# A change to a kernel

A Trainium2 kernel in raw Bass. Each change is traced through the code before it is run; then its result is given, and at the end why.

## The inputs

From the reference program:

~~~python
kernel_name = 'mk_macaron_d1_jaxref_r4_074989'
_drawn_inputs = setup_inputs
def setup_inputs(seed: int=0):
    np.random.seed(seed)
    _w = jnp.asarray
    def _L0_attn_setup():
        import jax, jax.numpy as jnp
        import numpy as np
        B, S, D, H = (4, 512, 256, 16)
        DH = D // H
        key = jax.random.key(seed)
        ks = jax.random.split(key, 9)
        sc = 0.02
        return {'x': jax.random.normal(ks[0], (B, S, D), jnp.float32), 'WQ': jax.random.normal(ks[1], (D, D), jnp.float32) * sc, 'bQ': jax.random.normal(ks[2], (D,), jnp.float32) * sc, 'WK': jax.random.normal(ks[3], (D, D), jnp.float32) * sc, 'bK': jax.random.normal(ks[4], (D,), jnp.float32) * sc, 'WV': jax.random.normal(ks[5], (D, D), jnp.float32) * sc, 'bV': jax.random.normal(ks[6], (D,), jnp.float32) * sc, 'WO': jax.random.normal(ks[7], (DH, D), jnp.float32) * sc, 'bO': jax.random.normal(ks[8], (D,), jnp.float32) * sc}
    _L0_attn_in = _L0_attn_setup()
    def _L0_ffn_setup():
        import jax, jax.numpy as jnp
        import numpy as np
        N_EXPERTS = 16
        TOP_K = 4
        HIDDEN = 256
        INTER = 128
        B, S = (2, 256)
        key = jax.random.key(seed)
        k1, k2, k3, k4, k5 = jax.random.split(key, 5)
        return {'hidden_states': jax.random.normal(k1, (B, S, HIDDEN), dtype=jnp.float32), 'gate_w': jax.random.normal(k2, (N_EXPERTS, HIDDEN), dtype=jnp.float32) * 0.02, 'w1': jax.random.normal(k3, (N_EXPERTS, HIDDEN, INTER), dtype=jnp.float32) * 0.02, 'w3': jax.random.normal(k4, (N_EXPERTS, HIDDEN, INTER), dtype=jnp.float32) * 0.02, 'w2': jax.random.normal(k5, (N_EXPERTS, INTER, HIDDEN), dtype=jnp.float32) * 0.02}
    _L0_ffn_in = _L0_ffn_setup()
    _d = {'L0_attn_x': _L0_attn_in['x'], 'L0_attn_WQ': _L0_attn_in['WQ'], 'L0_attn_bQ': _L0_attn_in['bQ'], 'L0_attn_WK': _L0_attn_in['WK'], 'L0_attn_bK': _L0_attn_in['bK'], 'L0_attn_WV': _L0_attn_in['WV'], 'L0_attn_bV': _L0_attn_in['bV'], 'L0_attn_WO': _L0_attn_in['WO'], 'L0_attn_bO': _L0_attn_in['bO'], 'L0_ffn_gate_w': _L0_ffn_in['gate_w'], 'L0_ffn_w1': _L0_ffn_in['w1'], 'L0_ffn_w3': _L0_ffn_in['w3'], 'L0_ffn_w2': _L0_ffn_in['w2']}
    _x0 = _d['L0_attn_x']
    _d['L0_attn_x'] = jax.random.normal(jax.random.fold_in(jax.random.key(seed), 1), (4, 1024, 256), dtype=_x0.dtype)
    del _x0
    return _d
def setup_inputs(seed=0):
    import zlib
    import numpy as np
    out = dict(_drawn_inputs(seed))
    spreads = {}
    factors = {'L0_attn_WQ': 8.0,
     'L0_attn_bQ': 8.0,
     'L0_attn_WK': 8.0,
     'L0_attn_bK': 8.0,
     'L0_attn_WV': 6.879,
     'L0_attn_bV': 8.0,
     'L0_attn_WO': 5.379,
     'L0_ffn_gate_w': 8.0,
     'L0_ffn_w1': 8.0,
     'L0_ffn_w3': 8.0,
     'L0_ffn_w2': 8.0}
    for name, (base, spread) in spreads.items():
        noise = np.random.default_rng([zlib.crc32(name.encode()), seed]).standard_normal(out[name].shape)
        drawn = base * np.exp(spread * noise) if base else spread * noise
        out[name] = jnp.asarray(drawn.astype(out[name].dtype))
    for name, factor in factors.items():
        out[name] = (out[name] * factor).astype(out[name].dtype)
    return out
~~~

## The kernel

This version passes the check below. Parts that the changes do not touch are left out, as marked.

~~~python
from contextlib import ExitStack
import concourse.bass as bass
from concourse import mybir
F32 = mybir.dt.float32
F32R = mybir.dt.float32r
BF16 = mybir.dt.bfloat16
U32 = mybir.dt.uint32
I32 = mybir.dt.int32
ALU = mybir.AluOpType
ACT = mybir.ActivationFunctionType
AX = mybir.AxisListType
P = 128
B, S, D = 4, 1024, 256
TOKENS = B * S
TILES = TOKENS // P
KT = D // P
CHUNK_TILES = 4
CHUNK = CHUNK_TILES * P
CHUNKS = TOKENS // CHUNK
E, TOP_K, INTER = 16, 4, 128
# ... lines 21 to 23 left out
BT = 8
BLOCKS = TILES // BT
SLOT_TILES = BT * TOP_K + E - 1
PAIRS = (SLOT_TILES + 1) // 2
# ... lines 28 to 40 stand in the diff
QT = S // P
HALF = 512
# ... lines 43 to 48 left out
class Steps:
    def __init__(self, eng, sem):
        self.eng, self.sem, self.n, self.base = eng, sem, 0, 0
    def then(self, ins, alone=False):
        ins.then_inc(self.sem, 1)
        self.n += 1
        self.eng.wait_ge(self.sem, self.base + self.n)
# ... lines 56 to 58 left out
class ChunkMoments:
    def __init__(self, nc, ctx):
        def sb(n, shape):
            return ctx.enter_context(nc.sbuf_tensor(f"chunk_{n}", shape, F32))
# ... lines 63 to 76 left out
        steps.then(ins, alone=True)
# ... lines 78 to 93 left out
class Norm:
    def __init__(self, nc, ctx, name, ready):
        def sb(n, shape, dt):
            return ctx.enter_context(nc.sbuf_tensor(f"{name}_{n}", shape, dt, side="right"))
        def sem(n):
            return ctx.enter_context(nc.semaphore(f"{name}_{n}"))
        self.ready, self.mv, self.rstd = ready, ready.mv, ready.rstd
        self.xn = sb("xn", [P, CHUNK_TILES, D], F32)
# ... lines 102 to 104 left out
        self.turned = ctx.enter_context(nc.psum_tensor(f"{name}_turned", [P, 2, HALF], F32))
# ... lines 106 to 113 left out
    def vector_apply(self, dve, x_res, c, tiles):
        for j in tiles:
            dve.tensor_scalar(self.xn[:, j, :].rearrange("p (a d) -> p a d", a=1),
                              x_res[:, bass.ds(c * CHUNK_TILES + j, 1), :],
                              self.mv[:, j, 0:1], self.rstd[:, j:j + 1],
                              ALU.subtract, ALU.mult).then_inc(self.xn_ready, 1)
# ... lines 120 to 127 left out
    def scalar_copy(self, act, j, k):
        act.wait_ge(self.turned_ready, k * CHUNK_TILES + j + 1)
        act.activation(self.xt[:, :, j * P:(j + 1) * P],
                       self.turned[:, j % 2, 0:KT * P].rearrange("p (h t) -> p h t", h=KT),
                       ACT.Copy).then_inc(self.xt_ready, 1)
    def scalar_hi(self, act, k, par):
        act.wait_ge(self.xt_ready, (k + 1) * CHUNK_TILES + 2)
        act.activation(self.xt_hi[:, bass.ds(par, 1), :, :], self.xt[:, :, :].rearrange("p (a h) t -> p a h t", a=1),
                       ACT.Copy).then_inc(self.hi_ready, 1)
    def vector_lo(self, dve, k, par):
        dve.wait_ge(self.hi_ready, k + 1)
        dve.tensor_tensor(self.xt_lo[:, bass.ds(par, 1), :, :], self.xt[:, :, :].rearrange("p (a h) t -> p a h t", a=1),
                          self.xt_hi[:, bass.ds(par, 1), :, :].bitcast(F32), ALU.subtract).then_inc(self.lo_ready, 1)
def three_passes(pe, out, a_hi, a_lo, b_hi, b_lo, first, last):
    pe.matmul(out, a_hi, b_hi, start=first, stop=False)
    pe.matmul(out, a_lo, b_hi, start=False, stop=False)
    return pe.matmul(out, a_hi, b_lo, start=False, stop=last)
class Moments:
    def __init__(self, nc, ctx):
        def sb(n, shape):
            return ctx.enter_context(nc.sbuf_tensor(f"moments_{n}", shape, F32))
# ... lines 149 to 155 left out
        self.nmr = sb("nmr", [P, 2, BT])
def tiles_of(n):
    return 1 if n % PAIRS == PAIRS - 1 and SLOT_TILES % 2 else 2
def ffn(nc, name, nth, scattered, row_gathered, gate_t, moments, chunk, x_in, x_res, ident, before_b, ones_b, gate_w, w1, w3, w2, xs_dram, ys_dram, out):
    with ExitStack() as ctx:
        def sb(n, shape, dt):
            return ctx.enter_context(nc.sbuf_tensor(f"{name}_{n}", shape, dt))
        def ps(n, shape):
            return ctx.enter_context(nc.psum_tensor(f"{name}_{n}", shape, F32))
        def sem(n):
# ... lines 166 to 178 stand in the diff
        shifted = sb("shifted", [P, BT, E], F32)
        expo = sb("expo", [P, BT, E], F32)
# ... lines 181 to 190 left out
        slot_numbers = sb("slot_numbers", [P, SLOT_TILES], F32)
        counts = sb("counts", [P, E, BT], F32)
        counted = sb("counted", [P, E + 1, BT], F32)
        n_tokens = sb("n_tokens", [P, E], F32)
        over = sb("over", [P, E, BT], F32)
# ... lines 196 to 216 stand in the diff
            head_cut = head.enter_context(nc.sbuf_tensor(f"{name}_head_cut", [P, 2, half], F32R))
        gathered = sb("gathered", [P, G_RING, TOP_K, D], F32)
# ... lines 219 to 222 left out
        gu_ps = ps("gu_ps", [P, 2, 2, GU])
        at_ps = ps("at_ps", [P, HALF])
        y_ps = ps("y_ps", [P, 2, 2, D])
# ... lines 226 to 228 left out
        gate_loaded = sem("gate_loaded")
        w_loaded = [sem(f"w_loaded{i}") for i in range(STAGES)]
# ... lines 231 to 236 stand in the diff
        veps_ready = sem("veps_ready")
        root_ready = sem("root_ready")
        rstd_ready = sem("rstd_ready")
        xn_ready = sem("xn_ready")
        turned = sem("turned")
# ... lines 242 to 255 left out
        dense_act_ready = sem("dense_act_ready")
        o_ready = sem("o_ready")
        o_added = sem("o_added")
        xs_loaded = [sem(f"xs_loaded{i}") for i in range(XS_RING)]
        xs_turned = sem("xs_turned")
        xs_hi_ready = sem("xs_hi_ready")
        xs_lo_ready = sem("xs_lo_ready")
        gu_ready = sem("gu_ready")
# ... lines 264 to 270 stand in the diff
        combined = sem("combined")
        stored = sem("stored")
        made = 1 if x_in is None else 0
        last = stored.num
# ... lines 275 to 280 stand in the diff
                offsets.append((2, e - SECOND))
            return offsets
        def slot_offsets(n):
            offsets = []
            for b, begin in ((2, SECOND - HEAD - 2), (3, THIRD)):
                if 0 <= n - begin < OFFSETS:
                    offsets.append((b, n - begin))
            return offsets
        def turned_at(b, i):
            return at_ps if b == 0 and i % 2 else f_ps
        def logits_at(b):
            return f_ps[:, 2 * P:3 * P] if b else y_ps[:, 0, 0, 0:P]
        @block.sync
        def _(sp):
            def load_weights(g):
                if g >= STAGES:
                    sp.wait_ge(w_lo_ready, g - STAGES + 1)
                for i, w in enumerate((w1, w3)):
                    for e in range(WGROUP):
                        sp.dma_start(w_stage[:, g % STAGES, e, :, i, :],
# ... lines 301 to 307 stand in the diff
            def clear(i):
                if i == 0:
                    sp.wait_ge(zero_ready, 1)
                at = xs_dram[i].rearrange("(p q) d -> p (q d)", p=P)
                zero = y[:, :, :, :].rearrange("p r j d -> p (r j d)")
                for c in range(0, ROWS // P * D, Y_RING * 2 * D):
# ... lines 314 to 320 stand in the diff
                load_x(1)
            load_weights(1)
# ... lines 323 to 334 left out
            def load_slots(n):
                b, p = n // PAIRS + 1, n % PAIRS
                if p == 0:
                    sp.wait_ge(scattered[b], 16 * BT * TOP_K * (nth + 1))
                if n >= XS_RING:
                    sp.wait_ge(xs_turned, n - XS_RING + 1)
                t = tiles_of(n)
                sp.dma_start(xs[:, n % XS_RING, 0:t, :],
                             xs_dram[(b + 1) % 2][2 * p * P:(2 * p + t) * P, :].rearrange("(j q) d -> q j d", q=P)
                             ).then_inc(xs_loaded[n % XS_RING], 16)
            def store_slots(n):
                b, p = n // PAIRS + 1, n % PAIRS
                t = tiles_of(n)
# ... lines 348 to 353 stand in the diff
                if n + XS_RING < N:
                    load_slots(n + XS_RING)
                store_slots(n)
            if out is not None:
                out_view = out.rearrange("b (j p) d -> b p j d", p=P)
                def store_out(b, first):
                    js = slice(first, first + CHUNK_TILES)
                    sp.dma_start(out_view[b][:, js, :], x_res[:, b * BT + js.start:b * BT + js.stop, :]).then_inc(stored, 16)
                sp.wait_ge(o_added, 2 * E)
                store_out(0, 0)
                for b in range(1, BLOCKS):
                    for first in range(0, BT, CHUNK_TILES):
                        sp.wait_ge(combined, TOP_K * ((b - 1) * BT + first + CHUNK_TILES))
                        store_out(b, first)
                sp.wait_ge(o_added, 4 * E)
                store_out(0, CHUNK_TILES)
                sp.wait_ge(stored, 16 * 2 * BLOCKS)
        @block.gpsimd
        def _(pool):
# ... lines 373 to 379 left out
            def square_root(b):
                pool.wait_ge(veps_ready, b + 1 - made)
                pool.tensor_tensor(root[:, :], veps[:, :], power[:, :], ALU.pow).then_inc(root_ready, 1)
            def cut_weights(g):
                pool.wait_ge(w_hi_ready, g + 1)
# ... lines 385 to 390 stand in the diff
                    pool.wait_ge(xs_turned, (b - 2) * PAIRS)
                elif x_in is not None:
                    pool.wait_ge(xs_zeroed[(b + 1) % 2], 16 * (ROWS // P // (Y_RING * 2)))
                for i in range(BT):
                    if i == ROOT_AT.get(b):
# ... lines 396 to 402 stand in the diff
                    stores = len([n for n in range(b * PAIRS) if n % Y_RING == r])
                    pool.wait_ge(y_stored[r], 16 * stores)
                for i in range(BT):
                    t = (b - 1) * BT + i
                    if t >= G_RING:
                        pool.wait_ge(combined, TOP_K * (t - G_RING + 1 + (t + 1) % 2))
                    for k in range(TOP_K):
                        pool.indirect_dma_start(gathered[:, t % G_RING, k, :], None, ys_dram[b],
                                                bass.IndirectOffsetOnAxis(index[:, b, i, k:k + 1], 0),
                                                bounds_check=SLOT_TILES * P - 1, oob_is_err=False
                                                ).then_inc(row_gathered[t % G_RING], 16)
            if x_in is not None:
# ... lines 415 to 424 stand in the diff
            pool.wait_ge(u_ready, E)
            for b in range(1, BLOCKS):
# ... lines 427 to 431 left out
        def _(act):
            def cut_weights(g):
                act.wait_ge(w_loaded[g % STAGES], 16 * w_dmas * (g // STAGES + 1))
# ... lines 435 to 449 stand in the diff
                if b * BT + i >= 2:
                    act.wait_ge(logit_ready, b * BT + i - 1)
                    if b == 0:
                        act.wait_ge(x_lo_ready, i - 1)
                act.activation(xt[:, i % 2, :, :], turned_at(b, i)[:, 0:KT * P].rearrange("p (h t) -> p h t", h=KT),
                               ACT.Copy).then_inc(xt_ready, 1)
                if b == 0:
                    act.wait_ge(xt_ready, i + 1)
                    c, j = divmod(i, CHUNK_TILES)
                    act.activation(x_hi[c][:, :, j * P:(j + 1) * P], xt[:, i % 2, :, :], ACT.Copy).then_inc(x_hi_ready, 1)
# ... lines 460 to 462 left out
            def front_take(b, o, late):
                if 4 <= o < 4 + BT // 2:
                    take_turned(b, 2 * (o - 4) + late)
# ... lines 466 to 470 left out
                    exponential(b)
            def cut_slots(n):
# ... lines 473 to 493 stand in the diff
                    act.wait_ge(y_stored[n % Y_RING], 16 * (n // Y_RING))
                elif n == 0 and x_in is not None:
                    for i in range(2):
                        act.wait_ge(xs_zeroed[i], 16 * (ROWS // P // (Y_RING * 2)))
                t = tiles_of(n)
                act.activation(y[:, n % Y_RING, 0:t, :], y_ps[:, n % 2, 0:t, :], ACT.Copy).then_inc(y_copied, 1)
# ... lines 500 to 507 stand in the diff
                    cut_weights(0)
                if i >= 1:
# ... lines 510 to 521 stand in the diff
                for b, o in head_offsets(e)[1:]:
                    front_take(b, o, 0)
                    front_make(b, o)
# ... lines 525 to 530 stand in the diff
                for b, o in slot_offsets(n):
# ... lines 532 to 546 stand in the diff
            dve.memset(ones[:, :], 1.0)
            dve.memset(counted[:, 0:1, 0:1], 0.0)
# ... lines 549 to 551 left out
            for j in range(SLOT_TILES):
# ... lines 553 to 578 left out
            def cut_dense(i):
                dve.wait_ge(x_hi_ready, i + 1)
                c, j = divmod(i, CHUNK_TILES)
                dve.tensor_tensor(x_lo[c][:, :, j * P:(j + 1) * P], xt[:, i % 2, :, :],
                                  x_hi[c][:, :, j * P:(j + 1) * P].bitcast(F32), ALU.subtract).then_inc(x_lo_ready, 1)
            def router(b):
# ... lines 585 to 591 left out
                dve.tensor_tensor(shifted[:, :, :], logit[:, :, :], top8[:, :, 0:1].broadcast_to([P, BT, E]),
                                  ALU.subtract).then_inc(shift_ready, 1)
# ... lines 594 to 608 left out
            def weigh(b):
# ... lines 610 to 614 left out
                to = score if b else dense_score
# ... lines 616 to 618 left out
            def count(b):
# ... lines 620 to 631 left out
            def place_rows(b):
# ... lines 633 to 636 left out
                dve.scalar_tensor_tensor(row[:, :, :], f_ps[:, 0:P].rearrange("p (i e) -> p i e", e=E), 1.0,
                                         base[:, :, :].rearrange("p e i -> p i e"), ALU.add, ALU.add).then_inc(prefix_taken, 1)
# ... lines 639 to 643 left out
                dve.tensor_scalar(index[:, b, :, :], row8[:, :, 0:TOP_K], 1.0, None, ALU.subtract).then_inc(index_ready, 1)
            def place_experts(b):
                steps.then(dve.tensor_tensor(
                    passed[:, :, :], tile_ends[:, 1:E + 1].rearrange("p (a e) -> p a e", a=1).broadcast_to([P, SLOT_TILES, E]),
                    slot_numbers[:, :].rearrange("p (j a) -> p j a", a=1).broadcast_to([P, SLOT_TILES, E]), ALU.is_le))
                steps.then(dve.tensor_reduce(expert_f[:, :], passed[:, :, :], AX.X, ALU.add))
                dve.tensor_scalar(expert_of[:, b % 2, :], expert_f[:, :], float(E - 1), None, ALU.min).then_inc(expert_ready, 1)
            def place_scores(b):
                shape = [P, BT, TOP_K, E]
                steps.then(dve.tensor_tensor(same[:, :, :, :], row[:, :, :].rearrange("p i (a e) -> p i a e", a=1).broadcast_to(shape),
                                             row8[:, :, 0:TOP_K].rearrange("p i (k a) -> p i k a", a=1).broadcast_to(shape),
                                             ALU.is_equal))
                steps.then(dve.tensor_tensor(same[:, :, :, :], same[:, :, :, :],
# ... lines 657 to 663 stand in the diff
            def combine(b, i, late):
                for k in range(2 * late, 2 * late + 2):
                    for j in range(2):
                        t = (b - 1) * BT + i + j
                        if k == 0:
                            dve.wait_ge(row_gathered[t % G_RING], 16 * TOP_K * (nth * (BLOCKS - 1) * BT // G_RING + t // G_RING + 1))
                        else:
                            dve.wait_ge(combined, TOP_K * ((b - 1) * BT + i) + 2 * k - 1 + j)
                        x = x_res[:, b * BT + i + j, :]
                        dve.scalar_tensor_tensor(x, gathered[:, t % G_RING, k, :], weight[:, b, i + j, k:k + 1],
                                                 x, ALU.mult, ALU.add).then_inc(combined, 1)
            def cut_slots(n):
                dve.wait_ge(xs_hi_ready, n + 1)
                w = tiles_of(n) * D
                dve.tensor_tensor(xs_lo[:, n % 2, 0:w], xt_ps[:, n % 2, 0:w], xs_hi[:, n % 2, 0:w].bitcast(F32),
                                  ALU.subtract).then_inc(xs_lo_ready, 1)
            def gate(n):
                dve.wait_ge(silu_ready, n + 1)
# ... lines 682 to 688 stand in the diff
                dve.wait_ge(dense_silu_ready, k + 1)
                dve.wait_ge(u_ready, k + 1)
                if k >= 2:
# ... lines 692 to 699 stand in the diff
                for i in range(half_tiles):
                    t = c * CHUNK_TILES + j * half_tiles + i
                    if e and i == 0:
                        dve.wait_ge(o_added, 2 * (k - 1) + j + 1)
                    ins = dve.scalar_tensor_tensor(x_res[:, t, :], y_ps[:, j, i, :], dense_score[:, t, e:e + 1],
                                                   x_res[:, t, :], ALU.mult, ALU.add)
                ins.then_inc(o_added, 1)
            if x_in is not None:
# ... lines 708 to 711 left out
                dve.tensor_copy(gate_t[:, :, :], y_ps[:, 1, 0, 0:KT * E].rearrange("p (h e) -> p h e", h=KT)).then_inc(gate_ready, 1)
# ... lines 713 to 719 left out
            for e in range(HEAD):
# ... lines 721 to 723 left out
                    choose(0)
                if e == 1:
# ... lines 726 to 731 stand in the diff
                    add_dense(e - 1, 1)
                for b, o in head_offsets(e)[1:]:
                    front(b, o)
            add_dense(HEAD - 1, 0)
            add_dense(HEAD - 1, 1)
            for n in range(-2, N + 1):
                if n + 2 < N:
# ... lines 739 to 744 stand in the diff
                    for late in range(2):
                        if n - late in COMBINE[b]:
                            combine(b, 2 * COMBINE[b].index(n - late), late)
                if n == MOMENTS_AT and chunk is not None:
                    chunk.vector_stats(dve, steps, x_res, 0, range(CHUNK_TILES))
            if chunk is not None:
                chunk.vector_rstd(dve, steps, 0)
            for e in range(TAIL + 2):
                if e < TAIL:
# ... lines 754 to 763 stand in the diff
                if i == 0 and b >= 2:
                    pe.wait_ge(prefix_taken, b - 1)
                pe.wait_ge(xn_ready, b * BT + i + 1)
                if b == 0 and i >= 2:
# ... lines 768 to 774 stand in the diff
                for h in range(KT):
                    ins = pe.matmul(logits_at(b)[:, i * E:(i + 1) * E], xt[:, i % 2, h, :], gate_t[:, h, :],
# ... lines 777 to 783 left out
            def front(b, o, late):
                i = 2 * (o - 4) + late
                if 0 < i <= BT:
# ... lines 787 to 793 stand in the diff
                if i == 0:
# ... lines 795 to 800 left out
                    if k == HEAD:
                        pe.wait_ge(xs_lo_ready, N)
                        pe.wait_ge(act_ready, N)
                        pe.wait_ge(y_copied, N)
                elif k >= 2:
                    pe.wait_ge(dense_act_ready, k - 1)
                to = (xt_ps[:, k % 2, :], gu_ps[:, k % 2, :, :].rearrange("p j c -> p (j c)"))[i]
                for h in range(KT):
                    ins = three_passes(pe, to, w_hi[:, e, h, i, :], w_lo[:, e, h, i, :], x_hi[c][:, h, :], x_lo[c][:, h, :],
                                       h == 0, h == KT - 1)
                ins.then_inc((g_ready, u_ready)[i], 1)
# ... lines 812 to 827 stand in the diff
                if n >= 2:
                    pe.wait_ge(xs_lo_ready, n - 1)
                else:
                    pe.wait_ge(dense_act_ready, HEAD)
                for j in range(tiles_of(n)):
                    for h in range(KT):
                        at = (j * KT + h) * P
                        ins = pe.transpose(xt_ps[:, n % 2, at:at + P], xs[:, n % XS_RING, j, h * P:(h + 1) * P], ident[:, :])
# ... lines 836 to 842 left out
            def up(n, of):
                pe.wait_ge(xs_lo_ready, n + 1)
                if n >= 2:
                    pe.wait_ge(act_ready, n - 1)
                for j in range(tiles_of(n)):
                    for h in range(KT):
                        at = (j * KT + h) * P
                        hi, lo = (t[:, bass.ds(of[j], 1), h, :, :].rearrange("p a i c -> p (a i c)") for t in (w_hi, w_lo))
                        ins = three_passes(pe, gu_ps[:, n % 2, j, :], xs_hi[:, n % 2, at:at + P], xs_lo[:, n % 2, at:at + P],
                                           hi, lo, h == 0, h == KT - 1)
                ins.then_inc(gu_ready, 1)
# ... lines 854 to 877 stand in the diff
            for i in range(BT):
# ... lines 879 to 882 left out
            for e in range(HEAD):
# ... lines 884 to 942 left out
def project(nc, norm, x_res, v_res, ident, weights, biases, parts, rows, done_with):
    with ExitStack() as ctx:
        def sb(n, shape, dt):
            return ctx.enter_context(nc.sbuf_tensor(f"proj_{n}", shape, dt))
        def sem(n):
            return ctx.enter_context(nc.semaphore(f"proj_{n}"))
# ... lines 949 to 973 left out
        def _(sp):
            sp.sem_clear(done_with)
            for i, w in enumerate(weights):
                sp.dma_start(w_stage[:, i, :, :], w.rearrange("(k p) n -> p k n", p=P)).then_inc(w_loaded[i], 16)
            with nc.allow_non_contiguous_dma(reason="two columns of biases"):
                for i in range(2):
                    sp.dma_start(bias_cols[:, i, :], biases[i].rearrange("(k p) -> p k", p=P)).then_inc(biases_loaded, 16)
            for i in range(2):
                sp.dma_start(bias_v[:, i, :], biases[2].rearrange("(a d) -> a d", a=1).broadcast_to([P, D])).then_inc(biases_loaded, 16)
            def store(c, load=None):
                for i in range(4):
                    if load is not None and i:
                        rows.load(sp, 0, load, range(4 * i - 4, 4 * i))
                    sp.wait_ge(third_ready, c * 4 + i + 5)
# ... lines 988 to 992 left out
            for done in stored:
                sp.wait_ge(done, 16 * (first + 1))
# ... lines 995 to 998 left out
            for done in stored:
                sp.wait_ge(done, 16 * (CHUNKS + 1))
        @block.scalar
        def _(act):
            for done in stored:
                act.sem_inc(done, 16)
            def second(c, i):
                act.wait_ge(rest_ready, c * 4 + i + 5)
                act.activation(cut[:, i, 1, :], rest[:, i, :], ACT.Copy).then_inc(second_ready, 1)
            def take(c, par, more):
                for i in range(4):
# ... lines 1010 to 1012 left out
                    act.activation(cut[:, i, 0, :], qk_ps[:, i, :], ACT.Identity,
                                   bias=bias_cols[:, i // 2, i % 2:i % 2 + 1]).then_inc(first_ready, 1)
# ... lines 1015 to 1023 left out
            def cut_weights(i):
                act.wait_ge(w_loaded[i], 16)
                act.activation(w_hi[:, i, :, :], w_stage[:, i, :, :], ACT.Copy).then_inc(w_hi_ready, 1)
# ... lines 1027 to 1038 left out
        def _(pool):
            def cut_weights(i):
                pool.wait_ge(w_hi_ready, i + 1)
                pool.tensor_tensor(w_lo[:, i, :, :], w_stage[:, i, :, :], w_hi[:, i, :, :].bitcast(F32),
                                   ALU.subtract).then_inc(w_lo_ready, 1)
# ... lines 1044 to 1060 left out
        def _(dve):
# ... lines 1062 to 1086 left out
            per, at = steps.n, steps.n
# ... lines 1088 to 1144 left out
def attention(nc, moments, x_res, v_res, ident, ident_b, mask_wide, wo, bo, rows):
    with ExitStack() as ctx:
        def sb(n, shape, dt):
            return ctx.enter_context(nc.sbuf_tensor(f"attn_{n}", shape, dt))
        def ps(n, shape):
            return ctx.enter_context(nc.psum_tensor(f"attn_{n}", shape, F32))
        def sem(n):
            return ctx.enter_context(nc.semaphore(f"attn_{n}"))
# ... lines 1153 to 1213 left out
        AHEAD = 16
        assert sum(beside_n) == len(banks)
        early = sum(beside_n[AHEAD:])
        def beside(n):
            at = sum(beside_n[AHEAD:n]) if n >= AHEAD else early + sum(beside_n[:n])
            return banks[at:at + beside_n[n]], 2 if n >= AHEAD else 1
        QUARTER = HALF // 2
# ... lines 1221 to 1226 left out
        COPY_AT, TURN_AT, INVERT_AT, OUTPUT_AT = 3, 5, 6, 10
# ... lines 1228 to 1240 left out
        def b_place(b, q, n, first=False):
            at = q * b_unit + n - 1 + (n > TURN_AT) + (first and n <= TURN_AT)
            return at % 2, b * QUADS * b_unit + at
        def b_place_values(b, q, more):
            at = (q + 1) * b_unit + (TURN_AT if more else -1)
# ... lines 1246 to 1269 left out
        def _(pool):
# ... lines 1271 to 1330 left out
            def square_root():
                pool.wait_ge(veps_ready, 1)
                pool.tensor_tensor(moments.root[:, :], moments.veps[:, :], moments.power[:, :], ALU.pow).then_inc(root_ready, 1)
            at = steps.n
# ... lines 1335 to 1339 left out
        def _(act):
# ... lines 1341 to 1345 left out
            def exponentials(b, q, n, first=False):
# ... lines 1347 to 1355 left out
                at = kt * P if heads == 1 else 0
# ... lines 1357 to 1386 left out
        def _(dve):
# ... lines 1388 to 1426 left out
            def add_output(b, pair):
                for i in (2 * pair, 2 * pair + 1):
                    bank, number = ring.take()
                    dve.wait_ge(a_ready, number + 1)
                    xs = x_res[:, bass.ds(b * QT, QT), :].rearrange("p (h j) d -> p h j d", h=2)[:, :, i, :]
# ... lines 1432 to 1494 left out
            at = steps.n
# ... lines 1496 to 1500 left out
        def _(pe):
# ... lines 1502 to 1516 left out
            def key_major(b, q, n, part, first=False):
# ... lines 1518 to 1522 left out
                if heads == 1:
                    at = max(part * HALF, kt * P)
# ... lines 1525 to 1532 left out
            def weigh(b, q, n, first=False):
                u = b * QUADS + q
                for kt, places in enumerate(WEIGH):
# ... lines 1536 to 1538 left out
                    at, end = max(quarter * QUARTER, kt * P), (quarter + 1) * QUARTER
# ... lines 1540 to 1663 left out
def program(nc, x, wq, bq, wk, bk, wv, bv, wo, bo, gate_w, w1, w3, w2, out):
    with ExitStack() as ctx:
        def sb(n, shape, dt):
            return ctx.enter_context(nc.sbuf_tensor(n, shape, dt))
        x_res = sb("x_res", [P, TILES, D], F32)
# ... lines 1669 to 1671 left out
        ident = sb("ident", [P, P], F32)
# ... lines 1673 to 1676 left out
        scattered = [ctx.enter_context(nc.semaphore(f"scattered{b}")) for b in range(BLOCKS)]
# ... lines 1678 to 1680 left out
        xs_dram = [nc.dram_tensor(f"xs_dram{b}", [ROWS, D], F32, kind="Internal").ap() for b in range(2)]
# ... lines 1682 to 1708 left out
~~~

## The check

Each version is built for the chip and then run in the instruction-level simulator with its race detector on. The run must end, and the outputs must be finite and agree with the reference within bounds. A version can fail by a data race, a semaphore race, a deadlock, NaN or inf, wrong values, a read of memory that it has not written, or a refusal by the build. The simulator fills memory that was never written with NaN and refuses most reads of bytes that still belong to an earlier tile.

## Change 1, to the kernel above

~~~diff
--- before.py
+++ after.py
@@ -28,13 +28,13 @@
 ROWS = 2 * PAIRS * P
 N = (BLOCKS - 1) * PAIRS
 GU = 2 * INTER
-XS_RING, Y_RING, G_RING = 5, 3, 4
-OFFSETS = 16
+XS_RING, Y_RING, G_RING = 4, 3, 4
+OFFSETS = 17
 HEAD, TAIL = 21, 11
-ROOT_AT = {1: 7, 2: 6}
+ROOT_AT = {1: 7}
 MOMENTS_AT = 45
-FIRST, SECOND, THIRD = 2, 13, 14
-COMBINE = {1: (47, 50, 54, 57), 2: (61, 64, 68, 71), 3: (3, 6, 8, 11)}
+FIRST, SECOND, THIRD = 2, 14, 17
+COMBINE = {1: (50, 53, 57, 60), 2: (64, 67, 70, N + 1), 3: (N + 4, N + 7, N + 9, N + 12)}
 H, DH = 16, 16
 QUAD = 4
 QUADS = H // QUAD
@@ -166,13 +166,13 @@
             return ctx.enter_context(nc.semaphore(f"{name}_{n}"))
         w_hi = sb("w_hi", [P, E, KT, 2, INTER], F32R)
         w_lo = sb("w_lo", [P, E, KT, 2, INTER], F32R)
-        w_down = sb("w_down", [P, E, D], F32)
-        gate_rows = sb("gate_rows", [E, D], F32)
+        w_down_hi = sb("w_down_hi", [P, E, D], F32R)
+        w_down_lo = sb("w_down_lo", [P, E, D], F32R)
         half = KT * CHUNK
         tail_cut = sb("tail_cut", [P, 2, half], F32R)
         stats, mv, veps, power = moments.stats, moments.mv, moments.veps, moments.power
         root, fix, rstd, nmr = moments.root, moments.fix, moments.rstd, moments.nmr
-        xn = sb("xn", [P, 2, BT, D], F32)
+        xn = sb("xn", [P, BT, D], F32)
         xt = sb("xt", [P, 2, KT, P], F32)
         logit = sb("logit", [P, BT, E], F32)
         top8 = sb("top8", [P, BT, 8], F32)
@@ -196,21 +196,22 @@
         n_tiles = sb("n_tiles", [P, E], F32)
         tile_ends = sb("tile_ends", [P, E + 1], F32)
         shift = sb("shift", [P, E], F32)
-        base = sb("base", [P, E, BT], F32)
+        base = counts
         row = sb("row", [P, BT, E], F32)
         row8 = sb("row8", [P, BT, 8], F32)
         index = sb("index", [P, BLOCKS, BT, TOP_K], U32)
-        passed = sb("passed", [P, SLOT_TILES, E], F32)
+        scratch = sb("scratch", [P, SLOT_TILES * E], F32)
+        passed = scratch[:, :].rearrange("p (j e) -> p j e", e=E)
         expert_f = sb("expert_f", [P, SLOT_TILES], F32)
         expert_of = sb("expert_of", [P, 2, SLOT_TILES], I32)
-        same = sb("same", [P, BT, TOP_K, E], F32)
+        same = scratch[:, 0:BT * TOP_K * E].rearrange("p (i k e) -> p i k e", i=BT, k=TOP_K)
         weight = sb("weight", [P, BLOCKS, BT, TOP_K], F32)
         xs = sb("xs", [P, XS_RING, 2, D], F32)
         xs_hi = sb("xs_hi", [P, 2, 2 * D], F32R)
         xs_lo = sb("xs_lo", [P, 2, 2 * D], F32R)
         silu = sb("silu", [P, 2, CHUNK], F32)
-        act_f = sb("act_f", [P, 2, CHUNK], F32)
-        act_t = sb("act_t", [P, 2, 2 * P], F32)
+        act_hi = sb("act_hi", [P, 2, 2 * P], F32R)
+        act_lo = sb("act_lo", [P, 2, 2 * P], F32R)
         y = sb("y", [P, Y_RING, 2, D], F32)
         with ExitStack() as head:
             w_stage = head.enter_context(nc.sbuf_tensor(f"{name}_w_stage", [P, STAGES, WGROUP, KT, 2, INTER], F32))
@@ -231,6 +232,10 @@
         w_down_loaded = [sem(f"w_down_loaded{i}") for i in range(4)]
         w_hi_ready = sem("w_hi_ready")
         w_lo_ready = sem("w_lo_ready")
+        w_down_hi_ready = sem("w_down_hi_ready")
+        w_down_lo_ready = sem("w_down_lo_ready")
+        dense_hi_ready = sem("dense_hi_ready")
+        dense_lo_ready = sem("dense_lo_ready")
         gate_turned = sem("gate_turned")
         gate_ready = sem("gate_ready")
         steps_sem = sem("steps")
@@ -264,7 +269,8 @@
         silu_ready = sem("silu_ready")
         act_ready = sem("act_ready")
         act_turned = sem("act_turned")
-        act_t_ready = sem("act_t_ready")
+        act_hi_ready = sem("act_hi_ready")
+        act_lo_ready = sem("act_lo_ready")
         y_ready = sem("y_ready")
         y_copied = sem("y_copied")
         y_stored = [sem(f"y_stored{i}") for i in range(Y_RING)]
@@ -275,6 +281,8 @@
         block = ctx.enter_context(nc.Block())
         w_dmas = 2 * WGROUP
         half_tiles = CHUNK_TILES // 2
+        def down_stage(i):
+            return xs[:, 2 * (i % 2):2 * (i % 2) + 2, :, :].rearrange("p a j d -> p (a j) d")
         def head_offsets(e):
             offsets = [(1, o) for o in (FIRST + 2 * e, FIRST + 2 * e + 1) if 4 <= o < OFFSETS]
             if e >= SECOND:
@@ -301,7 +309,9 @@
                                      w[g * WGROUP + e].rearrange("(k p) i -> p k i", p=P)).then_inc(w_loaded[g % STAGES], 16)
             def load_down(i):
                 es = slice(i * E // 4, (i + 1) * E // 4)
-                sp.dma_start(w_down[:, es, :], w2[es].rearrange("e p d -> p e d")).then_inc(w_down_loaded[i], 16)
+                if i >= 2:
+                    sp.wait_ge(w_down_lo_ready, i - 1)
+                sp.dma_start(down_stage(i), w2[es].rearrange("e p d -> p e d")).then_inc(w_down_loaded[i], 16)
             def load_x(c):
                 x_view = x_in.rearrange("b (j p) d -> b p j d", p=P)
                 sp.dma_start(x_res[:, c * BT:(c + 1) * BT, :], x_view[c]).then_inc(x_loaded[c], 16)
@@ -314,7 +324,7 @@
                     sp.dma_start(at[:, c:c + Y_RING * 2 * D], zero).then_inc(xs_zeroed[i], 16)
             if x_in is not None:
                 load_x(0)
-                sp.dma_start(gate_rows[:, :], gate_w).then_inc(gate_loaded, 16)
+                sp.dma_start(scratch[0:E, 0:D], gate_w).then_inc(gate_loaded, 16)
             load_weights(0)
             load_down(0)
             if x_in is not None:
@@ -348,6 +358,7 @@
                 sp.wait_ge(y_copied, n + 1)
                 sp.dma_start(ys_dram[b][2 * p * P:(2 * p + t) * P, :].rearrange("(j q) d -> q j d", q=P),
                              y[:, n % Y_RING, 0:t, :]).then_inc(y_stored[n % Y_RING], 16)
+            sp.wait_ge(w_down_lo_ready, 4)
             for n in range(XS_RING):
                 load_slots(n)
             for n in range(N):
@@ -385,6 +396,11 @@
                 gs = slice(g * WGROUP, (g + 1) * WGROUP)
                 pool.tensor_tensor(w_lo[:, gs, :, :, :], w_stage[:, g % STAGES, :, :, :, :], w_hi[:, gs, :, :, :].bitcast(F32),
                                    ALU.subtract).then_inc(w_lo_ready, 1)
+            def cut_down(i):
+                pool.wait_ge(w_down_hi_ready, i + 1)
+                es = slice(i * E // 4, (i + 1) * E // 4)
+                pool.tensor_tensor(w_down_lo[:, es, :], down_stage(i), w_down_hi[:, es, :].bitcast(F32),
+                                   ALU.subtract).then_inc(w_down_lo_ready, 1)
             def scatter(b):
                 pool.wait_ge(index_ready, b)
                 if b > 2:
@@ -396,7 +412,7 @@
                         square_root(b + 1)
                     for k in range(TOP_K):
                         pool.indirect_dma_start(xs_dram[(b + 1) % 2], bass.IndirectOffsetOnAxis(index[:, b, i, k:k + 1], 0),
-                                                xn[:, b % 2, i, :], None, bounds_check=ROWS - 1,
+                                                xn[:, i, :], None, bounds_check=ROWS - 1,
                                                 oob_is_err=False).then_inc(scattered[b], 16)
             def gather(b):
                 for r in range(Y_RING):
@@ -415,10 +431,14 @@
                 square_root(0)
             cut_weights(0)
             square_root(1)
+            cut_down(0)
             for g in range(1, WGROUPS):
                 cut_weights(g)
+                if g in (2, 4, 6):
+                    cut_down(g // 2)
             scatter(1)
             scatter(2)
+            square_root(3)
             scatter(3)
             pool.wait_ge(w_lo_ready, WGROUPS)
             pool.wait_ge(x_lo_ready, BT)
@@ -435,15 +455,19 @@
                 act.activation(w_hi[:, g * WGROUP:(g + 1) * WGROUP, :, :, :],
                                w_stage[:, g % STAGES, :, :, :, :],
                                ACT.Copy).then_inc(w_hi_ready, 1)
+            def cut_down(i):
+                act.wait_ge(w_down_loaded[i], 16)
+                es = slice(i * E // 4, (i + 1) * E // 4)
+                act.activation(w_down_hi[:, es, :], down_stage(i), ACT.Copy).then_inc(w_down_hi_ready, 1)
             def normalize(b, i):
                 if i == 0:
                     if b or x_in is not None:
                         act.wait_ge(rstd_ready, b + 1 - made)
+                    if b >= 1:
+                        act.wait_ge(turned, b * BT)
                     if b >= 2:
-                        act.wait_ge(turned, (b - 1) * BT)
-                    if b == 3:
-                        act.wait_ge(scattered[1], 16 * BT * TOP_K * (nth + 1))
-                act.activation(xn[:, b % 2, i, :], x_res[:, b * BT + i, :], ACT.Identity, bias=nmr[:, b % 2, i:i + 1],
+                        act.wait_ge(scattered[b - 1], 16 * BT * TOP_K * (nth + 1))
+                act.activation(xn[:, i, :], x_res[:, b * BT + i, :], ACT.Identity, bias=nmr[:, b % 2, i:i + 1],
                                scale=rstd[:, b % 2, i:i + 1]).then_inc(xn_ready, 1)
             def take_turned(b, i):
                 act.wait_ge(turned, b * BT + i + 1)
@@ -473,21 +497,25 @@
                 act.wait_ge(xs_turned, n + 1)
                 if n >= 2:
                     act.wait_ge(gu_ready, n - 1)
+                else:
+                    act.wait_ge(o_ready, 2 * HEAD)
                 w = tiles_of(n) * D
                 act.activation(xs_hi[:, n % 2, 0:w], xt_ps[:, n % 2, 0:w], ACT.Copy).then_inc(xs_hi_ready, 1)
             def gate(n):
                 act.wait_ge(gu_ready, n + 1)
                 if n >= 2:
-                    act.wait_ge(act_ready, n - 1)
+                    act.wait_ge(act_turned, n - 1)
+                else:
+                    act.wait_ge(dense_lo_ready, HEAD)
                 t = tiles_of(n)
                 act.activation(silu[:, n % 2, 0:t * INTER].rearrange("p (j i) -> p j i", j=t),
                                gu_ps[:, n % 2, 0:t, 0:INTER], ACT.Silu).then_inc(silu_ready, 1)
-            def copy_act(n):
+            def cut_act(n):
                 act.wait_ge(act_turned, n + 1)
                 if n >= 2:
                     act.wait_ge(y_ready, n - 1)
                 w = tiles_of(n) * P
-                act.activation(act_t[:, n % 2, 0:w], at_ps[:, 0:w], ACT.Copy).then_inc(act_t_ready, 1)
+                act.activation(act_hi[:, n % 2, 0:w], at_ps[:, 0:w], ACT.Copy).then_inc(act_hi_ready, 1)
             def copy_y(n):
                 act.wait_ge(y_ready, n + 1)
                 if n >= Y_RING:
@@ -500,8 +528,17 @@
             def dense_gate(k):
                 act.wait_ge(g_ready, k + 1)
                 if k >= 2:
-                    act.wait_ge(dense_act_ready, k - 1)
+                    act.wait_ge(dense_lo_ready, k - 1)
+                if k == HEAD:
+                    act.wait_ge(act_turned, N)
                 act.activation(silu[:, k % 2, :], xt_ps[:, k % 2, :], ACT.Silu).then_inc(dense_silu_ready, 1)
+            def dense_cut(k):
+                act.wait_ge(dense_act_ready, k + 1)
+                if k >= 2:
+                    act.wait_ge(o_ready, 2 * (k - 1))
+                if k == HEAD:
+                    act.wait_ge(gu_ready, N)
+                act.activation(xs_hi[:, k % 2, :], silu[:, k % 2, :], ACT.Copy).then_inc(dense_hi_ready, 1)
             for i in range(BT):
                 normalize(0, i)
                 if i == 1:
@@ -510,12 +547,14 @@
                     take_turned(0, i - 1)
             take_turned(0, BT - 1)
             cut_weights(1)
+            cut_down(0)
             exponential(0)
             front_make(1, 3)
             for e in range(HEAD):
                 for b, o in head_offsets(e)[:1]:
                     front_take(b, o, 0)
                 dense_gate(e)
+                dense_cut(e)
                 for b, o in head_offsets(e)[:1]:
                     front_make(b, o)
                     front_take(b, o, 1)
@@ -525,6 +564,8 @@
                     front_take(b, o, 1)
                 if 2 + e < WGROUPS:
                     cut_weights(2 + e)
+                    if e % 2 == 0:
+                        cut_down(1 + e // 2)
             for n in range(-2, N + 1):
                 if n + 2 < N:
                     cut_slots(n + 2)
@@ -532,15 +573,16 @@
                     front_take(b, o, 0)
                 if 0 <= n + 1 < N:
                     gate(n + 1)
+                if 0 <= n < N:
+                    cut_act(n)
                 for b, o in slot_offsets(n):
                     front_make(b, o)
                     front_take(b, o, 1)
-                if 0 <= n < N:
-                    copy_act(n)
                 if 0 <= n - 1 < N:
                     copy_y(n - 1)
             for e in range(TAIL):
                 dense_gate(HEAD + e)
+                dense_cut(HEAD + e)
         @block.vector
         def _(dve):
             steps = Steps(dve, steps_sem)
@@ -657,7 +699,7 @@
                                              score[:, :, :].rearrange("p i (a e) -> p i a e", a=1).broadcast_to(shape), ALU.mult))
                 steps.then(dve.tensor_reduce(weight[:, b, :, :], same[:, :, :, :], AX.X, ALU.add))
             parts = {0: early_stats, 1: late_stats, 3: inverse_root, 8: router, 9: compare, 10: choose, 11: weigh,
-                     12: count, 13: place_rows, 14: place_experts, 15: place_scores}
+                     13: count, 14: place_rows, 15: place_experts, 16: place_scores}
             def front(b, o):
                 if o in parts:
                     parts[o](b)
@@ -682,7 +724,7 @@
                 if n >= 2:
                     dve.wait_ge(act_turned, n - 1)
                 t = tiles_of(n)
-                dve.tensor_tensor(act_f[:, n % 2, 0:t * INTER].rearrange("p (j i) -> p j i", j=t), gu_ps[:, n % 2, 0:t, INTER:GU],
+                dve.tensor_tensor(silu[:, n % 2, 0:t * INTER].rearrange("p (j i) -> p j i", j=t), gu_ps[:, n % 2, 0:t, INTER:GU],
                                   silu[:, n % 2, 0:t * INTER].rearrange("p (j i) -> p j i", j=t),
                                   ALU.mult).then_inc(act_ready, 1)
             def dense_gate(k):
@@ -692,8 +734,17 @@
                     dve.wait_ge(o_ready, 2 * (k - 1))
                 if k == HEAD:
                     dve.wait_ge(act_turned, N)
-                dve.tensor_tensor(act_f[:, k % 2, :], gu_ps[:, k % 2, :, :].rearrange("p j c -> p (j c)"), silu[:, k % 2, :],
+                dve.tensor_tensor(silu[:, k % 2, :], gu_ps[:, k % 2, :, :].rearrange("p j c -> p (j c)"), silu[:, k % 2, :],
                                   ALU.mult).then_inc(dense_act_ready, 1)
+            def cut_act(n):
+                dve.wait_ge(act_hi_ready, n + 1)
+                w = tiles_of(n) * P
+                dve.tensor_tensor(act_lo[:, n % 2, 0:w], at_ps[:, 0:w], act_hi[:, n % 2, 0:w].bitcast(F32),
+                                  ALU.subtract).then_inc(act_lo_ready, 1)
+            def dense_cut(k):
+                dve.wait_ge(dense_hi_ready, k + 1)
+                dve.tensor_tensor(xs_lo[:, k % 2, :], silu[:, k % 2, :], xs_hi[:, k % 2, :].bitcast(F32),
+                                  ALU.subtract).then_inc(dense_lo_ready, 1)
             def add_dense(k, j):
                 c, e = divmod(k, E)
                 dve.wait_ge(o_ready, 2 * k + j + 1)
@@ -726,6 +777,7 @@
                     weigh(0)
                 if e:
                     add_dense(e - 1, 0)
+                dense_cut(e)
                 for b, o in head_offsets(e)[:1]:
                     front(b, o)
                 if e:
@@ -739,6 +791,8 @@
                     cut_slots(n + 2)
                 if 0 <= n + 1 < N:
                     gate(n + 1)
+                if 0 <= n < N:
+                    cut_act(n)
                 for b, o in slot_offsets(n):
                     front(b, o)
                 for b in (1, 2):
@@ -754,10 +808,14 @@
                     dense_gate(HEAD + e)
                 if 0 < e <= TAIL:
                     add_dense(HEAD + e - 1, 0)
+                if e < TAIL:
+                    dense_cut(HEAD + e)
+                if 0 < e <= TAIL:
                     add_dense(HEAD + e - 1, 1)
-                for late in range(2):
-                    if e - late in COMBINE[3]:
-                        combine(3, 2 * COMBINE[3].index(e - late), late)
+                for b in (2, 3):
+                    for late in range(2):
+                        if N + 1 + e - late in COMBINE[b]:
+                            combine(b, 2 * COMBINE[b].index(N + 1 + e - late), late)
         @block.tensor
         def _(pe):
             def turn(b, i):
@@ -768,7 +826,7 @@
                     pe.wait_ge(xt_ready, i - 1)
                 to = turned_at(b, i)
                 for h in range(KT):
-                    ins = pe.transpose(to[:, h * P:(h + 1) * P], xn[:, b % 2, i, h * P:(h + 1) * P], ident[:, :])
+                    ins = pe.transpose(to[:, h * P:(h + 1) * P], xn[:, i, h * P:(h + 1) * P], ident[:, :])
                 ins.then_inc(turned, 1)
             def logits(b, i):
                 pe.wait_ge(xt_ready, b * BT + i + 1)
@@ -787,7 +845,7 @@
                     logits(b, i - 1)
                 if 0 <= i < BT:
                     turn(b, i)
-                if o == 11 and late:
+                if o == 12 and late:
                     count_before(b)
             def dense_up(k, i):
                 c, e = divmod(k, E)
@@ -812,16 +870,17 @@
             def dense_down(k, j):
                 e = k % E
                 if j == 0:
-                    pe.wait_ge(dense_act_ready, k + 1)
+                    pe.wait_ge(dense_lo_ready, k + 1)
                     if k < E and e % 4 == 0:
-                        pe.wait_ge(w_down_loaded[e // 4], 16)
+                        pe.wait_ge(w_down_lo_ready, e // 4 + 1)
                 if k >= 1:
                     pe.wait_ge(o_added, 2 * (k - 1) + j + 1)
                 elif j == 0:
                     pe.wait_ge(shift_ready, 1)
                 for i in range(half_tiles):
                     at = (j * half_tiles + i) * P
-                    ins = pe.matmul(y_ps[:, j, i, :], act_f[:, k % 2, at:at + P], w_down[:, e, :], start=True, stop=True)
+                    ins = three_passes(pe, y_ps[:, j, i, :], xs_hi[:, k % 2, at:at + P], xs_lo[:, k % 2, at:at + P],
+                                       w_down_hi[:, e, :], w_down_lo[:, e, :], True, True)
                 ins.then_inc(o_ready, 1)
             def turn_slots(n):
                 pe.wait_ge(xs_loaded[n % XS_RING], 16 * (n // XS_RING + 1))
@@ -854,24 +913,25 @@
             def turn_act(n):
                 pe.wait_ge(act_ready, n + 1)
                 if n >= 1:
-                    pe.wait_ge(act_t_ready, n)
+                    pe.wait_ge(act_lo_ready, n)
                 for j in range(tiles_of(n)):
-                    ins = pe.transpose(at_ps[:, j * P:(j + 1) * P], act_f[:, n % 2, j * INTER:(j + 1) * INTER], ident[:, :])
+                    ins = pe.transpose(at_ps[:, j * P:(j + 1) * P], silu[:, n % 2, j * INTER:(j + 1) * INTER], ident[:, :])
                 ins.then_inc(act_turned, 1)
             def down(n, of):
-                pe.wait_ge(act_t_ready, n + 1)
+                pe.wait_ge(act_lo_ready, n + 1)
                 if n >= 2:
                     pe.wait_ge(y_copied, n - 1)
                 elif n == 0:
                     pe.wait_ge(o_added, 2 * HEAD)
                 for j in range(tiles_of(n)):
-                    ins = pe.matmul(y_ps[:, n % 2, j, :], act_t[:, n % 2, j * P:(j + 1) * P],
-                                    w_down[:, bass.ds(of[j], 1), :].rearrange("p a d -> p (a d)"), start=True, stop=True)
+                    hi, lo = (t[:, bass.ds(of[j], 1), :].rearrange("p a d -> p (a d)") for t in (w_down_hi, w_down_lo))
+                    ins = three_passes(pe, y_ps[:, n % 2, j, :], act_hi[:, n % 2, j * P:(j + 1) * P],
+                                       act_lo[:, n % 2, j * P:(j + 1) * P], hi, lo, True, True)
                 ins.then_inc(y_ready, 1)
             if x_in is not None:
                 pe.wait_ge(gate_loaded, 16)
                 for h in range(KT):
-                    ins = pe.transpose(y_ps[:, 1, 0, h * E:(h + 1) * E], gate_rows[:, h * P:(h + 1) * P], ident[0:E, 0:E])
+                    ins = pe.transpose(y_ps[:, 1, 0, h * E:(h + 1) * E], scratch[0:E, h * P:(h + 1) * P], ident[0:E, 0:E])
                 ins.then_inc(gate_turned, 1)
                 pe.wait_ge(gate_ready, 1)
             turn(0, 0)
~~~

### Trace

1. Hunks in order. Constants: `XS_RING` 5 to 4, `OFFSETS` 17, `ROOT_AT={1:7}`, SECOND 14, THIRD 17, new `COMBINE`. Buffers: `w_down` becomes `w_down_hi/lo` (F32R), `xn` loses its parity, `base = counts`, `passed`/`same`/gate rows share `scratch`, `act_f` merges into `silu`, `act_t` becomes `act_hi/lo`. Six semaphores are added and `act_t_ready` is removed. `down_stage` reuses `xs`. SP, Pool and Act gain down-weight waits or cuts. `normalize` waits change. Dense and slot activations are cut on Act and DVE. `count_before` moves to offset 12. `down` and `dense_down` take three passes.

2. Numbers: SLOT_TILES = 47, PAIRS = 24, N = 72, BLOCKS = 4. Block 1 has offsets 2+2e and 3+2e, so offset 16 falls at e=7. Block 2 has e-14 in the head (0..6 for e=14..20), then n+9: 7 at n=-2 and 16 at n=7. Block 3 has n-17: 0 at n=17 and 16 at n=33. No offset is skipped or repeated.

3. Space: +16384 for the second down copy; -1024, -8192, -512, -2048, -2048, -2048 for gate rows, xn, base, same, xs and the act buffers. Growth is 512 bytes per partition. Attention masks and some small buffers are left out, so no total can be formed. Semaphores grow by 4 net.

4. Can staging in `xs` be overwritten? `down_stage(i)` spans slots 0-1 or 2-3: four rows of D for four experts, matching `es`. Loads 0 and 1 use different halves. Load 2 waits `w_down_lo_ready` 1 and load 3 waits 2. Pool's cut follows `w_down_hi_ready`, so both readers are done by then. `sp.wait_ge(w_down_lo_ready, 4)` precedes `load_slots(0)`. Closed.

5. Can the down cuts deadlock? Act issues weights 1, then down 0; in the loop, weights 2 and down 1 (e=0), weights 4 and down 2, weights 6 and down 3. Pool issues weights 0, down 0, weights 1, weights 2, down 1, and so on. Pool's down 0 needs Act past weights 1, whose load does not need Pool's cut 1 for STAGES of at least 2. SP's order of `load_down(1..3)` against `load_weights` is left out. If load 3 stood before weights 2, a cycle would arise; the cadence g=2,4,6 on Pool suggests otherwise, but the printed lines do not settle it.

6. Dense path, k=0: Act writes silu[0]; DVE multiplies it in place after `dense_silu_ready` 1 and `u_ready` 1; Act makes xs_hi[0] after `dense_act_ready` 1; DVE makes xs_lo[0] after `dense_hi_ready` 1; PE waits `dense_lo_ready` 1. For k=2, silu[0] is rewritten after `dense_lo_ready` 1, and xs_hi[0] after `o_ready` 2, both halves of down 0. xs_lo inherits that order. The in-place operands are identical access patterns, so no shifted overlap arises.

7. Down weights: experts 0, 4, 8 and 12 need `w_down_lo_ready` 1 to 4. Act supplies the `w_down_hi_ready` counts that these follow before the loop and at e=0, 2, 4, without waiting on the downs that need them.

8. Does the extra wait on Act hold PE? DVE does `add_dense(e-1,0)`, which needs only lo count e, then `dense_cut(e)`, then fronts. Act cuts before `front_make`, so an exponential waiting for DVE's router cannot block the cut. PE's head order is unprinted. Act's late take follows the cut, hence follows `u_ready`. `logits(b, i - 1)` in the late front needs only the early take, so it can proceed either way.

9. Head to slots. Act's cut of slots 0 and 1 waits `o_ready` 42, freeing xs_hi/xs_lo of k=19 and 20. DVE completes `add_dense(HEAD - 1, 1)` before its slot cuts, already requiring PE's last head down before `up(0)`. Silu for n=0,1 waits `dense_lo_ready` 21.

10. Middle slot, n=30. silu[0] is rewritten after `act_turned` 29, the transpose of slot 28. `at_ps` is read by Act, then by DVE after `act_hi_ready` 31; PE's turn 31 waits `act_lo_ready` 31, so the shared bank has one accessor at a time. act_hi[0] waits `y_ready` 29, which is down(28). Act's order is gate(31), cut_act(30), makes, copy_y(29); DVE's is gate(31), cut_act(30), fronts. `turn_act(30)` needs DVE's gate(30) and cut_act(29), both from the preceding iteration. No cycle appears.

11. Slots to tail. k=21: silu waits `act_turned` 72; xs_hi waits `gu_ready` 72. These cover both parities. `dense_up(21)` retains `xs_lo_ready`, `act_ready` and `y_copied` at 72. In the last trip, k=31, DVE cuts before adding the second half of k=30, whose matmul needs only lo count 31. Fine.

12. PSUM accumulation: each `three_passes` starts with start=True and finishes before the other half of that y_ps bank starts. The Trainium skill's PSUM page says the start flag clears bits across the 2 KiB bank but not data, so the finished half keeps its sum. F32R operands are SBUF cuts written on Act and DVE/Pool, of the same sort as the passing up path.

13. Is single-buffer `xn` safe? Block 1 waits `turned` 8. Block 2 waits 16 and the full `scattered[1]`; block 3 waits 24 and `scattered[2]`. Each full count is 16·32 per call, and the DMA page requires the full count for completion. Block 1's scatter reaches `square_root(2)` at tile 7, needing stats at e=15, before Act normalizes block 2 at e=17. `scatter(2)` needs the index from offset 14, n=5. `square_root(3)` then needs stats at n=18 and serves inverse_root at n=20. `scatter(3)` needs n=31 and 24 turned pairs; its rows are loaded from pair 48. No circular wait.

14. Scratch: gate rows occupy columns 0..255 of 752; PE turns them and DVE reads the result before `passed` is first written at e=6. `passed` is reduced with a Steps wait before `same` is written, and the `same` reduce is waited too. `counts` and `base` have equal shapes; the body of `count` is left out, so whether counts is wanted after base's write cannot be settled. `place_rows` uses only base.

15. `count_before` at 12 late precedes DVE count at 13. For block 1 both fall in e=5, the first then the second offset; choose was in e=4. For block 2 they are n=3 and 4.

16. Combines: block 2 runs at 64/65, 67/68, 70/71 and tail 73/74 (e=0,1), each once. Block 3 is 76, 79, 81, 84, namely e=3/4, 6/7, 8/9, 11/12, and the loop ends at e=12. Gather t=16 waits combined 56, met at 71; t=18 waits 64, met at 74, before DVE asks for t=18 at 79. Gather 3's last store follows copy_y(71), independent of the tail.

17. Weighing: no fault was found in printed lines. The riskiest new access is `xs` as weight staging, closed by `sp.wait_ge(w_down_lo_ready, 4)`; next is the single `xn`, closed by `scattered[b - 1]`. Residual doubt rests on SP's unseen load order, the `base` alias and 512 bytes of space. The version is expected to pass.

Verdict before the run: it passes the check (chance of passing: 81 in 100).

### Result

The version passed the check. It also gave the right result on a Trainium2 chip.

## Why change 1 passed

A near version deadlocked:

~~~text
DeadlockException: Deadlock detected!
simulate(): machine quiescent with 13 timeline(s) still parked — deadlock:
  Core 0: ACT waits for DVE, DVE waits for ACT.
  Core 0: ACT is stuck at I-1620 (EventSemaphore, just before kernel.py:470): ffn1_rstd_ready (Sem137) is 3 and must be >= 4. DVE I-3185 (TensorScalarPtr, kernel.py:618) would add 1, but comes 6 instructions after I-3174, where DVE is stuck.
  Core 0: DVE is stuck at I-3174 (TensorTensor, kernel.py:742): ffn1_act_hi_ready (Sem168) is 20 and must be >= 21. ACT I-1625 (Activation, kernel.py:518) would add 1, but comes 4 instructions after I-1620, where ACT is stuck; 51 more instructions would add to it.
[cut]
~~~

From that version to this one:

~~~diff
--- before.py
+++ after.py
@@ -574,9 +574,9 @@
                 if 0 <= n + 1 < N:
                     gate(n + 1)
+                if 0 <= n < N:
+                    cut_act(n)
                 for b, o in slot_offsets(n):
                     front_make(b, o)
                     front_take(b, o, 1)
-                if 0 <= n < N:
-                    cut_act(n)
                 if 0 <= n - 1 < N:
                     copy_y(n - 1)
~~~

The riskiest point is the slot loop, where each `cut_act(n)` now runs first on Act, then on DVE. DVE issues `cut_act(n)`, which waits `act_hi_ready` n+1, before its fronts. With `THIRD` = 17, n=20 is block 3's offset 3: DVE's front is `inverse_root(3)`, and Act's `front_make` includes `normalize(3, 0)`, which waits `rstd_ready` 4.

In this version Act issues `cut_act(20)` before `front_make`. That releases DVE's low cut, DVE reaches `inverse_root(3)`, and `rstd_ready` becomes 4.

The near version issues `front_make` first. Its message shows Act stuck with `ffn1_rstd_ready` 3 of 4, and DVE stuck with `ffn1_act_hi_ready` 20 of 21. Each increment sits behind the other engine's wait.

Rule, from the code and the message: when two in-order engines both feed each other in one iteration, the producer of the first-awaited result must come before the wait that depends on the other's later work. The earlier kernel placed `copy_act` after the fronts safely, because only PE consumed `act_t_ready`; DVE had no `cut_act` ahead of `inverse_root`. In the head, `dense_cut(e)` likewise precedes the first `front_make`.

The trace in hindsight. The forecast was right. Step 10 wrote down the deciding order, "Act's order is gate(31), cut_act(30), makes" and "DVE's is gate(31), cut_act(30), fronts", but for n=30, without naming the `rstd_ready` wait at n=20. Step 8 gave the same argument only for the head.

Steps 5, 14 and the space part of 3 rested on left-out lines: the SP load order, the `base = counts` alias and the 512 bytes. The result settles all three for this version. Step 17 ranked `xs` staging first and omitted the Act and DVE order.

To carry over. When a value is newly cut on one engine and then on another inside a software-pipelined loop, pair both engines' issue orders at the iteration where each stage's cross-engine wait first falls, here `normalize` against `inverse_root` at n=20, not only at a generic middle trip.
